# A change to a kernel

A Trainium2 kernel in raw Bass. Each change is traced through the code before it is run; then its result is given, and at the end why.

## The inputs

From the reference program:

~~~python
kernel_name = 'mk_adaln_d2_jaxref_r8_059e0f'
~~~

The reference program's inputs, by name, type and shape:

~~~text
L0_attn_x: float32 [1, 2048, 128]
L0_attn_norm_g: float32 [128]
L0_attn_norm_b: float32 [128]
L0_attn_qw: float32 [128, 128]
L0_attn_kw: float32 [128, 128]
L0_attn_vw: float32 [128, 128]
L0_attn_ow: float32 [128, 128]
L0_attn_ob: float32 [128]
L0_attn_ffn_norm_g: float32 [128]
L0_attn_ffn_norm_b: float32 [128]
L0_attn_w1: float32 [256, 128]
L0_attn_b1: float32 [256]
L0_attn_w2: float32 [128, 256]
L0_attn_b2: float32 [128]
L0_ffn_w_router: float32 [128, 8]
L0_ffn_w1: float32 [8, 128, 512]
L0_ffn_b1: float32 [8, 512]
L0_ffn_w2: float32 [8, 512, 128]
L0_ffn_b2: float32 [8, 128]
L0_c: float32 [1, 128]
L0_wmod: float32 [128, 768]
L1_attn_W_in: float32 [512, 128]
L1_attn_conv_w: float32 [256, 1, 4]
L1_attn_conv_b: float32 [256]
L1_attn_A_log: float32 [256, 16]
L1_attn_W_dt: float32 [256, 64]
L1_attn_b_dt: float32 [256]
L1_attn_W_B: float32 [16, 128]
L1_attn_W_C: float32 [16, 128]
L1_attn_W_out: float32 [128, 256]
L1_ffn_w_freq_real: float32 [128, 128]
L1_ffn_w_freq_imag: float32 [128, 128]
L1_ffn_bias: float32 [128]
L1_c: float32 [1, 128]
L1_wmod: float32 [128, 768]
~~~

## The kernel

This version passes the check below. Parts that the changes do not touch are left out, as marked.

~~~python
from contextlib import ExitStack
import numpy as np
import concourse.bass as bass
from concourse import mybir
ALU = mybir.AluOpType
ACT = mybir.ActivationFunctionType
AX = mybir.AxisListType
F32 = mybir.dt.float32
F32R = mybir.dt.float32r
BF16 = mybir.dt.bfloat16
P = 128
T = 2048
D = 128
TC = 512
NC = T // TC
NJ = TC // P
HEADS = 16
DH = D // HEADS
E = 8
HID = 512
NK = HID // P
NG = 6
NS = 16
DI = 256
ND = DI // P
TAPS = 4
RANK = 64
EPS = 1e-5
# ... lines 29 to 35 stand in the diff
COLS = ["norm_g", "norm_b", "ob", "ffn_g", "ffn_b", "b1_0", "b1_1", "b2", "conv_b0", "conv_b1",
        "b_dt0", "b_dt1", "c0", "c1", "gamma"]
COL = {n: i for i, n in enumerate(COLS)}
def build(nc, a, out):
    ctx = ExitStack()
    with ctx:
        def sb(name, shape, dt=F32):
            return ctx.enter_context(nc.sbuf_tensor(name, shape, dt))
        def ps(name):
            return ctx.enter_context(nc.psum_tensor(name, [P, TC], F32))
        def sem(name):
            return ctx.enter_context(nc.semaphore(name))
        cols = sb("cols", [P, len(COLS)])
        ident = sb("ident", [P, P])
        later = sb("later", [P, E, E + 1])
        sel = sb("sel", [96, 2 * NS], BF16)
        w_router = sb("w_router", [P, E])
# ... lines 53 to 58 left out
        w_cx = sb("w_cx", [P, ND, TAPS, P])
        w_dt = sb("w_dt", [P, ND, P])
        w_bc = sb("w_bc", [P, 96])
        w_out = sb("w_out", [P, ND, P])
        a_neg = sb("a_neg", [P, ND, NS])
# ... lines 64 to 110 left out
        qk_lo = sbe("qk_lo", [P, 4, TC], F32R)
        vp = sbe("vp", [P, TC])
        att_t = sbe("att_t", [P, TC])
        nrm = sbe("nrm", [P, 2 * NJ])
        rnm = sbe("rnm", [P, 2 * NJ])
        x3T = sbe("x3T", [P, 2, TC])
        S = sbe("S", [P, DH, TC])
        q2 = sbe("q2", [P, 2, TC])
        rb = sbe("rb", [P, 4, TC])
        w_mod = S[:, 0:3, :].rearrange("p a b -> p (a b)").rearrange("p (l n) -> p l n", l=2)
        Qsb = sbe("Qsb", [P, 4, TC])
        ln0_x = Qsb[:, :, :].rearrange("p a (j d) -> p (a j) d", d=D)
        ZA = sbe("ZA", [P, 2, TC])
        ZAs = sbe("ZAs", [P, 2, TC])
        h1 = sbe("h1", [P, 4, TC])
        w_e1 = sbe("w_e1", [P, E, HID])
        early.close()
# ... lines 128 to 133 stand in the diff
        lg = sb("lg", [P, NJ, E])
        ex = sb("ex", [P, NJ, E])
        pr = sb("pr", [P, NJ, E])
        s4 = sb("s4", [P, 3, NJ])
        rank = sb("rank", [P, NJ, E])
        dA = sb("dA", [P, 2 * 2 * ND, TC])
        Hs = sb("Hs", [P, 2 * ND, TC])
        Zev = sb("Zev", [P, 2 * ND, TC])
        Zod = sb("Zod", [P, ND, TC])
# ... lines 143 to 158 stand in the diff
        pO, pY0, pY1, pB = (ps(n) for n in ("pO", "pY0", "pY1", "pB"))
        pH01 = ctx.enter_context(nc.psum_tensor("pH01", [P, 2, TC], F32))
        pH0, pH1 = pH = [pH01[:, 0, :], pH01[:, 1, :]]
        pCT = ctx.enter_context(nc.psum_tensor("pCT", [P, 2, TC], F32))
        pC, pQ = pCT[:, 0, :], pCT[:, 1, :]
        pY = [pY0, pY1]
        pT = pH1
        pU = pCT
        def j4(ap):
            return ap.rearrange("p (j d) -> p j d", j=NJ)
        def half_of(t, c):
            return t[:, ND * (c % 2):ND * (c % 2) + ND, 0:WIDTHS[c]]
        def blocks(c):
            return WIDTHS[c] // P
        def rows_of(t, c):
            first = sum(WIDTHS[:c]) // P
            return t[:, first:first + blocks(c), :]
        def tokens(bank, c):
            return bank[:, 0:WIDTHS[c]].rearrange("p (j d) -> p j d", d=P)
        def alone(p):
            return p + AHEAD >= NL * E
        def col(n):
            return cols[:, COL[n]:COL[n] + 1]
        names = """ld_small ld_attn ld_ffn ld_moe ld_mam
            silu_c_ready mod_mm set_cb set_dve set_pool w_hi h2_hi h2_lo fr_mm fr_sb fft_mm fft_w exp_A neg_A
            ln_stats ln_rstd ln_xn ln_tr ln_evac conv_w
            gn_m gn_mm gn_v gn_r gn_ready xn_ready
            att_pick att_qkv att_sq att_hi att_lo att_ss att_nr att_r att_rb att_rbs att_vp
# ... lines 187 to 193 stand in the diff
        ld_x = [sem(f"ld_x{c}") for c in range(NC)]
        mam_c = [sem(f"mam_c{i}") for i in range(NCB)]
        NSM, NAT, NFF, NMO, NMA = 6, 2, 2, 5, 10
        c_rows = nc.dram_tensor("c_rows", (NL, NS, TC), F32).ap()
        block = ctx.enter_context(nc.Block())
        def later_stages():
            def between(p, o):
                c, at = p // NP, 2 * (p % NP) + o
                tail, front = c - 1, c + 1
                plan = []
                if 0 <= tail:
                    plan += [(2, "gate", tail), (2, "project", tail), (3, "ln_stats", tail), (4, "ln_apply", tail),
                             (5, "ln_turn", tail, 2), (6, "fft", tail)]
                if 0 < c + 3 < NL:
                    plan += [(12, "ln_stats", c + 3), (13, "ln_apply", c + 3), (13, "ln_turn", c + 3, 0)]
# ... lines 209 to 217 stand in the diff
            yield from [("route", 0), ("turn", 0), ("weigh", 0)]
            for p in range(-AHEAD, NL * NP):
                for o in range(2):
                    yield ("half", p, o)
                    yield from between(p, o)
            yield from [("total", NL * NP - 1), ("gate", NL - 1), ("project", NL - 1), ("ln_stats", NL - 1),
                        ("ln_apply", NL - 1), ("ln_turn", NL - 1, 2), ("fft", NL - 1)]
        turns = [(0, 0)] + [(k[0], c) for stage, c, *k in later_stages() if stage == "ln_turn"]
        E0, E1, E2 = ({c: NC + i + 1 for i, (which, c) in enumerate(turns) if which == n} for n in range(3))
        @block.sync
        def _(sp):
            sp.dma_start(cols[:, :], a["cols"]).then_inc(s["ld_small"], 16)
            xv = a["x"].rearrange("(c j p) d -> c p j d", c=NC, j=NJ)
            for c in range(NC):
                sp.dma_start(X[:, c * NJ:(c + 1) * NJ, :], xv[c]).then_inc(ld_x[c], 16)
                if c == 0:
                    sp.dma_start(ident[:, :], a["ident"]).then_inc(s["ld_small"], 16)
# ... lines 235 to 243 left out
            for n, t in (("w_in", w_in), ("w_dt", w_dt), ("w_bc", w_bc), ("w_out", w_out), ("a_log", a_neg),
                         ("w_freq", w_freq), ("conv_row", w_cx), ("part_row", part_row), ("later", later), ("dft", dft)):
                src = a[n].to_broadcast([P, ND, TAPS, P]) if n == "conv_row" else a[n]
# ... lines 247 to 251 left out
            for c in range(NL):
                w = WIDTHS[c]
                sp.wait_ge(s["mam_bcs"], c + 1)
                sp.dma_start(c_rows[c][:, 0:w], BCf[NS:2 * NS, c % 2, 0:w]).then_inc(s["mam_cd"], 16)
                sp.wait_ge(s["mam_cd"], 16 * (c + 1))
                for k in range(NP):
# ... lines 258 to 260 left out
                    rows = c_rows[c:c + 1, 2 * k:2 * k + 2, 0:w].to_broadcast([P, 2, w])
                    q = p % NCB
                    sp.dma_start(Crow[:, 2 * q:2 * q + 2, 0:w], rows).then_inc(mam_c[q], 16)
                if c:
                    store(c - 1)
            store(NL - 1)
            sp.wait_ge(s["out_done"], 16 * NL)
        @block.gpsimd
        def _(pool):
            chain = [0]
            def link(ins):
                ins.then_inc(s["pool_chain"], 1)
                chain[0] += 1
                pool.wait_ge(s["pool_chain"], chain[0])
            L = [0]
            def ln(c):
                J = blocks(c)
                pool.wait_ge(s["ln_stats"], L[0] + 1)
                pool.wait_ge(s["ln_xn"], L[0])
                pool.tensor_scalar(ln_nm[:, 0:J], ln_mv[:, 0:J, 0], -1.0, None, ALU.mult)
                link(pool.tensor_scalar(ln_ve[:, 0:J], ln_mv[:, 0:J, 1], EPS, None, ALU.add))
                link(pool.tensor_tensor(ln_rs[:, 0:J], ln_ve[:, 0:J], mhalf[:, 0:J], ALU.pow))
                pool.tensor_tensor(ln_nb[:, 0:J], ln_nm[:, 0:J], ln_rs[:, 0:J], ALU.mult).then_inc(s["ln_rstd"], 1)
                L[0] += 1
# ... lines 285 to 288 left out
            def output(p, o):
                m, w = 2 * p + o, WIDTHS[p // NP]
# ... lines 291 to 295 left out
                elif alone(p):
# ... lines 297 to 305 left out
                pool.tensor_tensor(Z, Hs[:, 2 * o:2 * o + 2, 0:w],
                                   Crow[:, 2 * (p % NCB) + o:2 * (p % NCB) + o + 1, 0:w].to_broadcast([P, ND, w]),
                                   ALU.mult).then_inc(s["mam_z"], 1)
                done["mam_z"] = m + 1
            def pair(p):
                h, w = slice(2 * (p % 2), 2 * (p % 2) + 2), WIDTHS[p // NP]
# ... lines 312 to 314 left out
                pool.tensor_tensor(ZS[:, h, 0:w], Zev[:, h, 0:w], Zod[:, :, 0:w], ALU.add).then_inc(s["mam_zs"], 1)
                done["mam_zs"] = p + 1
            link(pool.memset(mhalf[:, :], -0.5))
            pool.memset(ones[:, :], 1.0).then_inc(s["set_pool"], 1)
            for c in range(NC):
                jj = slice(c * NJ, (c + 1) * NJ)
                pool.wait_ge(s["ln_stats"], c + 1)
                link(pool.tensor_scalar(ln0_ve[:, jj], ln0_mv[:, jj, 1], EPS, None, ALU.add))
                pool.tensor_tensor(ln0_rs[:, jj], ln0_ve[:, jj], mhalf[:, :], ALU.pow).then_inc(s["ln_rstd"], 1)
            L[0] = NC
            gn(0)
            def expert_weights(q):
# ... lines 327 to 335 left out
                pool.tensor_tensor(w_e1l[:, part, :], w_e1[:, part, :], w_e1h[:, part, :].bitcast(F32),
                                   ALU.subtract).then_inc(s["set_pool"], 1)
# ... lines 338 to 342 left out
            for d in range(ND):
                pool.tensor_tensor(w_cx[:, d, :, :], w_cx[:, d, :, :], w_in[:, d:d + 1, :].to_broadcast([P, TAPS, P]),
                                   ALU.mult).then_inc(s["conv_w"], 1)
            for c in range(NC):
                for r in range(NR):
# ... lines 348 to 357 left out
                    pool.tensor_tensor(ZAs[:, R % 2, :], ZA[:, 0, :], ZA[:, 1, :], ALU.add).then_inc(s["att_zs"], 1)
                if c < NC // 2:
                    expert_weights(c)
            gn(1)
            ln(0)
            for q in range(NC // 2, NC):
                expert_weights(q)
            pool.tensor_tensor(w_out[:, :, :], w_out[:, :, :], gates[:, 2:3, :].to_broadcast([P, ND, P]),
                               ALU.mult).then_inc(s["set_pool"], 1)
            for stage, c, *k in later_stages():
                if stage == "ln_stats":
                    ln(c)
                elif stage == "half":
                    p, o = c, k[0]
                    if p >= 0:
                        output(p, o)
                        if o and not alone(p):
                            pair(p)
                elif stage == "rows":
# ... lines 377 to 382 stand in the diff
                    link(pool.tensor_tensor(st[32:64, :], bc[32:64, :], st[32:64, :], ALU.subtract))
                    link(pool.tensor_tensor(P1[64:96, 0:w], bc[64:96, :], st[64:96, :], ALU.subtract))
                    link(pool.tensor_tensor(bc[64:96, :], bc[64:96, :], st[64:96, :], ALU.subtract))
                    pool.tensor_tensor(st[64:96, :], bc[64:96, :], P1[64:96, 0:w], ALU.subtract).then_inc(s["mam_st"], 1)
                    pool.wait_ge(s["mam_st"], c + 1)
                elif stage == "route":
                    w = WIDTHS[c]
                    pool.wait_ge(s["h2_hi"], c + 1)
                    pool.wait_ge(s["ln_evac"], E0[c])
                    if c >= 2:
# ... lines 393 to 408 stand in the diff
                        pool.wait_ge(s["out_done"], 16 * c)
                    J = blocks(c)
                    pool.tensor_tensor(outb[:, 0:J, :], rows_of(X, c), bias_row[:, None, :].to_broadcast([P, J, D]),
                                       ALU.add).then_inc(s["fft_b"], 1)
        @block.vector
        def _(vec):
            chain = [0]
            L = [0]
            def link(ins):
                ins.then_inc(s["vec_chain"], 1)
                chain[0] += 1
                vec.wait_ge(s["vec_chain"], chain[0])
            def sig(ins, name, count):
                ins.then_inc(s[name], 1)
                vec.wait_ge(s[name], count)
            def ln_stats(c):
                Xc = rows_of(X, c)
                vec.wait_ge(s["ln_rstd"], L[0])
                L[0] += 1
                for j in range(blocks(c)):
                    ins = vec.bn_stats(ln_st[:, j, :], Xc[:, j, :])
                link(ins)
                for j in range(blocks(c)):
                    ins = vec.bn_aggr(ln_mv[:, j, :], ln_st[:, j, :])
                ins.then_inc(s["ln_stats"], 1)
            def gn(g, gamma, beta):
                link(vec.bn_aggr(gn_mv[:, :], gn_st[:, :, :].rearrange("p c k -> p (c k)")))
                vec.tensor_copy(gn_me[:, 0:1], gn_mv[:, 0:1])
                vec.scalar_tensor_tensor(gn_me[:, 1:2], gn_mv[:, 0:1], gn_mv[:, 0:1], gn_mv[:, 1:2],
                                         ALU.mult, ALU.add).then_inc(s["gn_m"], 1)
                vec.wait_ge(s["gn_mm"], g + 1)
                link(vec.tensor_copy(gn_g[:, :], pO[:, 0:2]))
                link(vec.scalar_tensor_tensor(gn_ve[:, :], gn_g[:, 0:1], gn_g[:, 0:1], gn_g[:, 1:2],
                                              ALU.mult, ALU.subtract))
                vec.tensor_scalar(gn_ve[:, :], gn_ve[:, :], -1.0, EPS, ALU.mult, ALU.add).then_inc(s["gn_v"], 1)
                vec.wait_ge(s["gn_r"], g + 1)
                link(vec.tensor_tensor(gn_sb[:, 0:1], gn_rs[:, :], col(gamma), ALU.mult))
                link(vec.scalar_tensor_tensor(gn_sb[:, 1:2], gn_g[:, 0:1], gn_sb[:, 0:1], col(beta),
                                              ALU.mult, ALU.subtract))
                vec.tensor_scalar(gn_sb[:, 1:2], gn_sb[:, 1:2], -1.0, None, ALU.mult).then_inc(s["gn_ready"], 1)
            def ln0_stats(c):
# ... lines 450 to 452 left out
                link(ins)
                for j in range(c * NJ, (c + 1) * NJ):
                    ins = vec.bn_aggr(ln0_mv[:, j, :], ln0_st[:, j, :])
                ins.then_inc(s["ln_stats"], 1)
            def modulation(l):
                vec.wait_ge(s["mod_mm"], 2 * l + 2)
                vec.tensor_copy(mods[:, 4 * l:4 * l + 4], [pT, pB][l][:, 0:4])
                link(vec.tensor_copy(gates[:, 2 * l:2 * l + 2, :], [pO, pY0][l][:, 0:256].rearrange("p (g d) -> p g d", g=2)))
                mc = mods[:, 4 * l:4 * l + 4].rearrange("p (a b) -> p a b", b=2)[:, :, 1]
                vec.tensor_scalar(mc, mc, 1.0, None, ALU.add).then_inc(s["set_dve"], 1)
            def clamp_gates():
                link(vec.tensor_scalar(gate_t[:, :, :], gates[:, :, :], 0.0, 2.0, ALU.is_ge, ALU.mult))
                link(vec.scalar_tensor_tensor(gates[:, :, :], gates[:, :, :], -1.0, gates[:, :, :], ALU.mult, ALU.max))
                link(vec.tensor_scalar(gates[:, :, :], gates[:, :, :], 0.25, None, ALU.max))
                link(vec.scalar_tensor_tensor(gates[:, :, :], gate_t[:, :, :], -1.0, gates[:, :, :], ALU.add, ALU.mult))
# ... lines 468 to 476 left out
            for c in range(NC):
                vec.wait_ge(s["ln_rstd"], c + 1)
                vec.wait_ge(s["ln_stats"], c + 1)
                for j in range(c * NJ, (c + 1) * NJ):
                    ins = vec.tensor_scalar(ln0_x[:, j, :], X[:, j, :], ln0_mv[:, j, 0:1], ln0_rs[:, j:j + 1],
                                            ALU.subtract, ALU.mult)
                ins.then_inc(s["ln_xn"], 1)
            L[0] = NC
# ... lines 485 to 488 left out
            link(ins)
            gn(0, "norm_g", "norm_b")
            def qk_parts(c):
                for k in range(2):
                    vec.wait_ge(s["att_hi"], 2 * c + k + 1)
                    vec.wait_ge(s["att_sq"], 2 * c + k + 1)
                    vec.tensor_tensor(qk_lo[:, 2 * (c % 2) + k, :], pY[k][:, :], qk_hi[:, 2 * (c % 2) + k, :].bitcast(F32),
                                      ALU.subtract).then_inc(s["att_lo"], 1)
            def norms(c):
                vec.wait_ge(s["att_nr"], c + 1)
                link(vec.tensor_scalar(nrm[:, :], nrm[:, :], 1e-12, None, ALU.max))
                vec.reciprocal(rnm[:, :], nrm[:, :]).then_inc(s["att_r"], 1)
            def values(c):
                vec.wait_ge(s["att_qkv"], 3 * c + 3)
                vec.wait_ge(s["att_rbs"], 2 * c + 2)
                sig(vec.tensor_tensor(vp[:, :], pB[:, :], rb[:, 2 * (c % 2) + 1, :], ALU.mult), "att_vp", c + 1)
            def finish(c):
                vec.wait_ge(s["att_ow"], NR * (c + 1))
                link(vec.scalar_tensor_tensor(att_t[:, :], pO[:, :], float(1.0 / np.sqrt(DH)), rb[:, 2 * (c % 2), :],
                                              ALU.mult, ALU.mult))
                sig(vec.scalar_tensor_tensor(hT[:, c, :], att_t[:, :], col("ob"), hT[:, c, :], ALU.add, ALU.add),
                    "att_x2", c + 1)
                link(vec.bn_stats(gn_st[:, c, :], hT[:, c, :]))
# ... lines 512 to 519 left out
            for c in range(NC):
                for r in range(NR):
# ... lines 522 to 524 left out
                    for o in range(2):
                        i = 2 * r + o
                        vec.wait_ge(s["att_kb"], 2 * R + o + 1)
                        sig(vec.tensor_tensor(pH[o][:, :], pH[o][:, :], vp[:, :], ALU.mult), "att_u", 2 * R + o + 1)
                        sig(vec.tensor_tensor_scan(S[:, i, :], col("gamma").to_broadcast([P, TC]), pH[o][:, :],
                                                   S[:, i, TC - 1:TC] if c else 0.0, ALU.mult, ALU.add),
# ... lines 531 to 539 left out
            vec.tensor_copy(g_freq[:, 1, :], pH1[:, 0:P]).then_inc(s["fr_sb"], 1)
# ... lines 541 to 546 left out
            def ffn_x1(c):
                vec.wait_ge(s["ffn_tok"], c + 1)
                Xc = X[:, c * NJ:(c + 1) * NJ, :]
                sig(vec.tensor_tensor(Xc, Xc, j4([pB, pC][c % 2][:, :]), ALU.add), "ffn_x1", c + 1)
            for c in range(NC):
# ... lines 552 to 554 left out
                vec.scalar_tensor_tensor(x3T[:, c % 2, :], pY[c % 2][:, :], col("b2"), hT[:, c, :], ALU.add,
                                         ALU.add).then_inc(s["ffn_x3"], 1)
                if c:
                    ffn_x1(c - 1)
                if c == 1:
                    ln_stats(0)
            ffn_x1(NC - 1)
            def route(c):
# ... lines 563 to 568 left out
                link(vec.tensor_reduce(mx, logits, AX.X, ALU.max))
                vec.tensor_tensor(lg[:, 0:J, :], logits, over(mx), ALU.subtract).then_inc(s["moe_lg"], 1)
                vec.wait_ge(s["moe_ex"], c + 1)
                link(vec.tensor_reduce(sm, ex[:, 0:J, :], AX.X, ALU.add))
                link(vec.reciprocal(rs, sm))
                link(vec.tensor_tensor(pr[:, 0:J, :], ex[:, 0:J, :], over(rs), ALU.mult))
                full = [P, J, E, E]
                G, M = cmp_[:, 0, 0:J, :, :], cmp_[:, 1, 0:J, :, :]
                link(vec.tensor_tensor(G, pr[:, 0:J, None, :].to_broadcast(full), pr[:, 0:J, :, None].to_broadcast(full), ALU.is_gt))
                link(vec.tensor_tensor(M, G, later[:, None, :, 0:E].to_broadcast(full), ALU.mult))
                link(vec.tensor_tensor(G, M, M.rearrange("p t i j -> p t j i"), ALU.subtract))
                link(vec.tensor_reduce(rank[:, 0:J, :], G, AX.X, ALU.add))
                link(vec.tensor_tensor(rank[:, 0:J, :], rank[:, 0:J, :], later[:, None, :, E].to_broadcast([P, J, E]), ALU.is_lt))
                sig(vec.tensor_tensor(wts[:, c % 2, 0:J * E].rearrange("p (t e) -> p t e", e=E), rank[:, 0:J, :], pr[:, 0:J, :],
                                      ALU.mult), "moe_w", c + 1)
            def weigh(c):
                vec.wait_ge(s["moe_bias"], c + 1)
                Xc = rows_of(X, c)
                sig(vec.tensor_tensor(Xc, Xc, tokens(pT, c), ALU.add), "moe_xb", c + 1)
            def moe_acc(g):
                c, e = divmod(g, E)
                vec.wait_ge(s["moe_g2"], NK * (g + 1))
                for j in range(blocks(c)):
                    Xj = rows_of(X, c)[:, j, :]
                    ins = vec.scalar_tensor_tensor(Xj, pO[:, j * P:(j + 1) * P], wts[:, c % 2, j * E + e:j * E + e + 1], Xj,
                                                   ALU.mult, ALU.add)
# ... lines 595 to 602 stand in the diff
                m = 2 * p + o
                if p >= 0:
                    c, k = divmod(p, NP)
                    n, w = 2 * k + o, WIDTHS[c]
                    vec.wait_ge(s["mam_bB"], m + 1)
                    vec.tensor_tensor(pU[:, :, 0:w], half_of(u, c), pB[:, None, 0:w].to_broadcast([P, ND, w]),
                                      ALU.mult).then_inc(s["mam_ub"], 1)
                if o == 0 and 0 <= p + AHEAD - 2 < NL * E:
                    moe_acc(p + AHEAD - 2)
                if p < 0:
                    return
                vec.wait_ge(s["mam_ub"], m + 1)
                vec.wait_ge(s["mam_dA"], ND * (m + 1))
                if m >= 2:
                    vec.wait_ge(s["mam_z"], m - 1)
                for d in range(ND):
                    vec.tensor_tensor_scan(Hs[:, 2 * o + d, 0:w], dA[:, 4 * (p % 2) + 2 * o + d, 0:w], pU[:, d, 0:w],
                                           HL[:, d, n:n + 1] if c else 0.0, ALU.mult, ALU.add).then_inc(s["mam_sc"], 1)
                vec.wait_ge(s["mam_sc"], 2 * m + 2)
                if c + 1 < NL:
                    vec.tensor_reduce(HL[:, :, n], Hs[:, 2 * o:2 * o + 2, w - 1:w], AX.X, ALU.max)
            def gate(c):
                vec.wait_ge(s["mam_y"], NS // 2 * (c + 1))
                for d in range(ND):
                    vec.tensor_tensor(y2[:, d, 0:WIDTHS[c]], pY[d][:, 0:WIDTHS[c]], half_of(gz, c)[:, d, :], ALU.mult).then_inc(s["mam_y2"], 1)
            def project(c):
                vec.wait_ge(s["mam_o"], c + 1)
                Xc = rows_of(X, c)
                sig(vec.tensor_tensor(Xc, Xc, tokens(pT, c), ALU.add), "mam_x", c + 1)
            def fft(c):
# ... lines 633 to 635 left out
                sig(vec.tensor_tensor(ob, tokens(pT, c), ob, ALU.add), "fft_x", c + 1)
            vec.memset(h3T[:, 0:HALO], 0.0).then_inc(s["mam_hist"], 1)
            for stage, c, *k in later_stages():
                if stage == "ln_stats":
                    ln_stats(c)
                elif stage == "half":
                    half(c, *k)
                elif stage in ("route", "weigh", "step", "gate", "project", "fft"):
                    {"route": route, "weigh": weigh, "step": step, "gate": gate, "project": project,
                     "fft": fft}[stage](c)
        @block.scalar
        def _(act):
            chain = [0]
            L = [0]
            A = [NC]
            def link(ins):
                ins.then_inc(s["act_chain"], 1)
                chain[0] += 1
                act.wait_ge(s["act_chain"], chain[0])
# ... lines 655 to 659 left out
            nc.scalar.activation(silu_c[:, :], cols[:, COL["c0"]:COL["c0"] + 2], ACT.Silu).then_inc(s["silu_c_ready"], 1)
            def ln_apply(c):
                act.wait_ge(s["ln_rstd"], A[0] + 1)
                act.wait_ge(s["ln_tr"], A[0])
                for j in range(blocks(c)):
                    ins = nc.scalar.activation(ln_x[:, j, :], rows_of(X, c)[:, j, :], ACT.Identity,
                                               bias=ln_nb[:, j:j + 1], scale=ln_rs[:, j:j + 1])
                ins.then_inc(s["ln_xn"], 1)
                A[0] += 1
            def ln(dest, c, m, high=None):
                act.wait_ge(s["ln_tr"], L[0] + 1)
                w = WIDTHS[c]
                if high is not None:
                    nc.scalar.activation(high, pT[:, 0:w], ACT.Identity, bias=mods[:, m:m + 1],
                                         scale=mods[:, m + 1:m + 2]).then_inc(s["h2_hi"], 1)
                nc.scalar.activation(dest, pT[:, 0:w], ACT.Identity, bias=mods[:, m:m + 1],
                                     scale=mods[:, m + 1:m + 2]).then_inc(s["ln_evac"], 1)
                L[0] += 1
            act.wait_ge(s["set_dve"], 1)
            for c in range(NC):
                act.wait_ge(s["ln_tr"], c + 1)
                nc.scalar.activation(hT[:, c, :], pCT[:, c % 2, :], ACT.Identity, bias=mods[:, 0:1],
                                     scale=mods[:, 1:2]).then_inc(s["ln_evac"], 1)
            L[0] = NC
            def xn_of(k, c):
# ... lines 685 to 687 left out
                nc.scalar.activation(xn[:, c % 2, :], hT[:, c, :], ACT.Identity, bias=gn_sb[:, 1:2],
                                     scale=gn_sb[:, 0:1]).then_inc(s["xn_ready"], 1)
# ... lines 690 to 726 left out
            nc.scalar.activation(a_neg[:, :, :], a_neg[:, :, :], ACT.Exp).then_inc(s["exp_A"], 1)
            act.wait_ge(s["set_dve"], 3)
            xn_of(1, 0)
            for c in range(NC):
                if c + 1 < NC:
                    xn_of(1, c + 1)
                for m in range(2):
                    act.wait_ge(s["ffn_h"], 2 * c + m + 1)
                    if c >= 2:
                        act.wait_ge(s["ffn_o"], c - 1)
                    nc.scalar.activation(h1[:, 2 * (c % 2) + m, :], pH[m][:, :], ACT.Silu,
                                         bias=col(f"b1_{m}")).then_inc(s["ffn_silu"], 1)
                if c == 3:
                    ln_apply(0)
                    ln(h2T[:, 0:WIDTHS[0]], 0, 2, h2h[:, 0, 0:WIDTHS[0]])
            def route(c):
                act.wait_ge(s["moe_lg"], c + 1)
                nc.scalar.activation(ex[:, 0:blocks(c), :], lg[:, 0:blocks(c), :], ACT.Exp).then_inc(s["moe_ex"], 1)
            def turn(c):
                act.wait_ge(s["moe_wt"], c + 1)
                nc.scalar.copy(wT[:, :], pT[:, P:2 * P]).then_inc(s["moe_wts"], 1)
            def x_part(c, d):
                w = WIDTHS[c]
# ... lines 750 to 756 stand in the diff
                w = WIDTHS[c]
                act.wait_ge(s["mam_bc"], c + 1)
                if c >= 2:
                    act.wait_ge(s["mam_cd"], 16 * (c - 1))
                nc.scalar.copy(BCf[:, c % 2, 0:w], pT[0:96, 0:w]).then_inc(s["mam_bcs"], 1)
                act.wait_ge(s["mam_bcs"], c + 1)
# ... lines 763 to 785 stand in the diff
                    e, w = g % E, WIDTHS[g // E]
                    act.wait_ge(s["moe_h"], n + 1)
                    if n >= NG:
                        act.wait_ge(s["moe_g2"], n - NG + 1)
                    nc.scalar.activation(gel[:, n % NG, 0:w], pH[n % 2][:, 0:w], ACT.Gelu_apprx_tanh,
                                         bias=b_e1[:, NK * e + k:NK * e + k + 1]).then_inc(s["moe_g"], 1)
# ... lines 792 to 798 stand in the diff
                    n = 2 * k + r // 2
                    nc.scalar.activation(dA[:, 4 * (p % 2) + r, 0:WIDTHS[c]], half_of(dt, c)[:, r % 2, :], ACT.Exp,
                                         scale=a_neg[:, r % 2, n:n + 1]).then_inc(s["mam_dA"], 1)
            def half(p, o):
                nxt = p + 1 if 0 <= p + 1 < NL * NP else None
                if p + AHEAD < NL * E:
                    hidden(p + AHEAD, (2 * o, 2 * o + 1))
                if nxt is not None and o == (nxt % NP == 0):
                    decays(nxt)
            for stage, c, *k in later_stages():
                if stage == "ln_apply":
                    ln_apply(c)
                elif stage == "ln_turn":
# ... lines 812 to 820 stand in the diff
            L = [0]
            held = {}
            def use(bank, free, count):
                if bank in held:
                    pe.wait_ge(s[held[bank][0]], held[bank][1])
                held[bank] = (free, count)
            def ln(c):
                use(1, "ln_evac", L[0] + 1)
                pe.wait_ge(s["ln_xn"], L[0] + 1)
                for j in range(blocks(c)):
                    ins = nc.tensor.transpose(pT[:, j * P:(j + 1) * P], ln_x[:, j, :], ident[:, :])
                ins.then_inc(s["ln_tr"], 1)
                L[0] += 1
            def gn(g):
                pe.wait_ge(s["gn_m"], g + 1)
                mm(pO[:, 0:2], group_avg[:, :], gn_me[:, :], start=True, stop=True).then_inc(s["gn_mm"], 1)
            pe.wait_ge(s["ld_small"], 16 * NSM)
            pe.wait_ge(s["set_cb"], 2)
            for l in range(2):
                def wm(k):
                    return w_mod[:, l, k * P:(k + 1) * P]
                for i, k in enumerate((0, 1, 3, 4)):
                    mm([pT, pB][l][:, i:i + 1], wm(k), silu_c[:, l:l + 1], start=True, stop=True)
                for i, k in enumerate((2, 5)):
                    ins = mm([pO, pY0][l][:, i * P:(i + 1) * P], silu_cb[:, l, :], wm(k), start=True, stop=True)
# ... lines 846 to 855 left out
            L[0] = NC
# ... lines 857 to 861 left out
            def qkv(c):
# ... lines 863 to 865 left out
                for k in range(2):
                    mm(pY[k][:, :], w_qkv[:, k, :], xn[:, c % 2, :], start=True, stop=True).then_inc(s["att_qkv"], 1)
            def v_part(c):
                if c:
                    pe.wait_ge(s["att_vp"], c)
                mm(pB[:, :], w_qkv[:, 2, :], xn[:, c % 2, :], start=True, stop=True).then_inc(s["att_qkv"], 1)
            def norms(c):
# ... lines 873 to 875 left out
                for k in range(2):
                    for j in range(NJ):
                        ins = mm(pY1[:, k * NJ + j:k * NJ + j + 1], q2[:, k, j * P:(j + 1) * P], ones[:, 0:1],
                                 start=True, stop=True)
                ins.then_inc(s["att_ss"], 1)
            def spread(c):
                pe.wait_ge(s["att_r"], c + 1)
                for k in range(2):
                    for j in range(NJ):
                        r = rnm[:, k * NJ + j:k * NJ + j + 1].to_broadcast([P, P])
                        ins = mm(pY[k][:, j * P:(j + 1) * P], r, ident[:, :], start=True, stop=True)
                    ins.then_inc(s["att_rb"], 1)
            def replicate(bank, c, k, i):
                mm(bank, pick[:, i, :], qk_hi[:, 2 * (c % 2) + k, :], start=True, stop=False)
                return mm(bank, pick[:, i, :], qk_lo[:, 2 * (c % 2) + k, :], start=False, stop=True)
            def out_part(R):
# ... lines 892 to 895 left out
                mm(pO[:, :], w_o[:, :], ZAs[:, R % 2, :], start=(r == 0), stop=(r == NR - 1)).then_inc(s["att_ow"], 1)
            def k_row(R, o):
# ... lines 898 to 904 left out
                replicate(pH[o], c, 1, 2 * r + o).then_inc(s["att_kb"], 1)
            for stage in (qkv, norms, spread):
                stage(0)
# ... lines 908 to 924 left out
            for k in range(2):
                mm(pH[k][:, 0:P], w_freq[:, k, :], dft[:, 0, :], start=True, stop=False)
                mm(pH[k][:, 0:P], w_freq[:, 1 - k, :], dft[:, 1 + k, :], start=False, stop=True).then_inc(s["fr_mm"], 1)
            out_part(NR * NC - 2)
            pe.wait_ge(s["fr_sb"], 2)
            mm(pH0[:, 0:P], g_freq[:, 0, :], dft[:, 0, :], start=True, stop=False)
            mm(pH0[:, 0:P], g_freq[:, 1, :], dft[:, 2, :], start=False, stop=True).then_inc(s["fft_mm"], 1)
# ... lines 932 to 934 left out
            def ffn_tok(c):
# ... lines 936 to 938 left out
                for j in range(NJ):
                    ins = mm([pB, pC][c % 2][:, j * P:(j + 1) * P], x3T[:, c % 2, j * P:(j + 1) * P], diag_ga[:, :],
                             start=True, stop=True)
                ins.then_inc(s["ffn_tok"], 1)
            for c in range(NC):
                pe.wait_ge(s["xn_ready"], NC + c + 1)
                for m in range(2):
                    if c:
                        pe.wait_ge(s["ffn_silu"], 2 * c + m - 1)
                    elif m == 0:
                        pe.wait_ge(s["fft_w"], 1)
                    mm(pH[m][:, :], w_f1[:, m, :], xn[:, c % 2, :], start=True, stop=True).then_inc(s["ffn_h"], 1)
                if c:
                    ffn_tok(c - 1)
                for m in range(2):
# ... lines 954 to 956 left out
                    ins = mm(pY[c % 2][:, :], w_f2[:, m, :], h1[:, 2 * (c % 2) + m, :], start=(m == 0), stop=(m == 1))
# ... lines 958 to 960 left out
            def route(c):
# ... lines 962 to 965 left out
                use(1, "moe_w", c + 1)
                for j in range(blocks(c)):
                    ins = mm(pT[:, j * E:(j + 1) * E], h[:, j * P:(j + 1) * P], w_router[:, :], start=True, stop=True)
                ins.then_inc(s["moe_rt"], 1)
            def turn(c):
                use(1, "moe_wts", c + 1)
                nc.tensor.transpose(pT[:, P:2 * P], wts[:, c % 2, :], ident[:, :]).then_inc(s["moe_wt"], 1)
            def weigh(c):
                use(1, "moe_xb", c + 1)
                for j in range(blocks(c)):
                    ins = mm(pT[:, j * P:(j + 1) * P], wT[:, :], b_e2[:, j, :], start=True, stop=True)
                ins.then_inc(s["moe_bias"], 1)
            def up(g, k):
                n = NK * g + k
                use(n % 2, "moe_g", n + 1)
                c, part, w = g // E % 2, slice(k * P, (k + 1) * P), WIDTHS[g // E]
                if k == 0 and g % E == 0:
                    pe.wait_ge(s["h2_lo"], g // E + 1)
                if k == 0 and g < E and g % (E // NC) == 0:
                    pe.wait_ge(s["set_pool"], 5 + 2 * (g // (E // NC)))
                mm(pH[n % 2][:, 0:w], w_e1h[:, g % E, part], h2h[:, c, 0:w], start=True, stop=False)
                mm(pH[n % 2][:, 0:w], w_e1h[:, g % E, part], h2l[:, c, 0:w], start=False, stop=False)
                mm(pH[n % 2][:, 0:w], w_e1l[:, g % E, part], h2h[:, c, 0:w], start=False, stop=True).then_inc(s["moe_h"], 1)
            def down(g, k):
                n = NK * g + k
                if k == 0 and g:
                    pe.wait_ge(s["moe_acc"], g)
                pe.wait_ge(s["moe_g"], n + 1)
                J = blocks(g // E)
                for j in range(J):
                    ins = mm(pO[:, j * P:(j + 1) * P], gel[:, n % NG, j * P:(j + 1) * P], w_e2[:, NK * (g % E) + k, :],
                             start=(k == 0 and j == 0), stop=(k == NK - 1 and j == J - 1), skip_group_check=True)
                ins.then_inc(s["moe_g2"], 1)
            def half(p, o):
# ... lines 1000 to 1010 stand in the diff
                    down(g - 1, 2 * o + 1)
            def x_part(c, d):
                w = WIDTHS[c]
                pe.wait_ge(s["ln_evac"], E1[c])
# ... lines 1015 to 1023 stand in the diff
                mm(pT[0:96, 0:WIDTHS[c]], w_bc[:, :], h4T[:, 0:WIDTHS[c]], start=True, stop=True).then_inc(s["mam_bc"], 1)
# ... lines 1025 to 1031 stand in the diff
                    use(d, "mam_gz", 2 * c + d + 1)
                    mm(pH[d][:, 0:WIDTHS[c]], w_in[:, ND + d, :], h4T[:, 0:WIDTHS[c]], start=True, stop=True).then_inc(s["mam_zp"], 1)
            def row_b(m):
                c, n = divmod(m, NS)
                w = WIDTHS[c]
                if n == 0:
                    pe.wait_ge(s["mam_st"], c + 1)
                if m:
                    pe.wait_ge(s["mam_ub"], m)
                mm(pB[:, 0:w], sel[:, n:n + 1].to_broadcast([96, P]), ST[:, c % 2, 0:w], start=True, stop=True).then_inc(s["mam_bB"], 1)
            def total(p):
                c, k = divmod(p, NP)
                if k == 0 and c:
                    pe.wait_ge(s["mam_y2"], 2 * c)
                h, w = 2 * (p % 2), WIDTHS[c]
                if alone(p):
                    for o, Z in ((0, Zev), (1, ZS)):
                        pe.wait_ge(s["mam_z"], 2 * p + o + 1)
                        for d in range(ND):
                            ins = mm(pY[d][:, 0:w], ident[:, :], Z[:, h + d, 0:w], start=(k == 0 and o == 0),
                                     stop=(k == NP - 1 and o == 1))
                else:
                    pe.wait_ge(s["mam_zs"], p + 1)
                    for d in range(ND):
                        ins = mm(pY[d][:, 0:w], ident[:, :], ZS[:, h + d, 0:w], start=(k == 0), stop=(k == NP - 1))
                ins.then_inc(s["mam_y"], 1)
            def project(c):
# ... lines 1059 to 1061 left out
                use(1, "mam_x", c + 1)
                for j in range(blocks(c)):
                    for d in range(ND):
                        ins = mm(pT[:, j * P:(j + 1) * P], y2[:, d, j * P:(j + 1) * P], w_out[:, d, :],
                                 start=(d == 0), stop=(d == 1))
                ins.then_inc(s["mam_o"], 1)
            def fft(c):
                use(1, "fft_x", c + 1)
                pe.wait_ge(s["ln_evac"], E2[c])
                for j in range(blocks(c)):
                    ins = mm(pT[:, j * P:(j + 1) * P], h4T[:, j * P:(j + 1) * P], w_fft[:, :], start=True, stop=True)
                ins.then_inc(s["fft_o"], 1)
            for stage, c, *k in later_stages():
                if stage == "ln_turn":
                    ln(c)
                elif stage == "half":
                    half(c, *k)
                elif stage in ("route", "turn", "weigh", "x_part", "rows", "dt_part", "z_part", "total", "project", "fft"):
                    {"route": route, "turn": turn, "weigh": weigh, "x_part": x_part, "rows": rows, "dt_part": dt_part,
                     "z_part": z_part, "total": total, "project": project, "fft": fft}[stage](c, *k)
def constants():
    n = np.arange(D)
    turn = 2 * np.pi * (np.outer(n, n) % D) / D
    dft = np.stack([np.cos(turn), np.sin(turn), -np.sin(turn)], 1).astype(np.float32)
# ... lines 1086 to 1093 left out
def kernel(**inputs):
# ... lines 1095 to 1100 left out
    def rows(w, n):
# ... lines 1102 to 1111 left out
    conv = v["L1_attn_conv_w"][:, 0, :].reshape(ND, P, TAPS).transpose(0, 2, 1)
# ... lines 1113 to 1118 left out
    arrays = {
# ... lines 1120 to 1122 left out
        "w_f1": tiles(v["L0_attn_w1"].T, 2), "w_f2": rows(v["L0_attn_w2"].T, 2),
# ... lines 1124 to 1127 left out
        "w_in": tiles(v["L1_attn_W_in"].T, 4), "w_dt": tiles(w_dt, ND),
        "w_bc": np.concatenate([bc, bc, bc], 1), "w_out": rows(v["L1_attn_W_out"].T, ND),
        "a_log": rows(v["L1_attn_A_log"], ND),
# ... lines 1131 to 1142 left out
~~~

## The check

Each version is built for the chip and then run in the instruction-level simulator with its race detector on. The run must end, and the outputs must be finite and agree with the reference within bounds. A version can fail by a data race, a semaphore race, a deadlock, NaN or inf, wrong values, a read of memory that it has not written, or a refusal by the build. The simulator fills memory that was never written with NaN and refuses most reads of bytes that still belong to an earlier tile.

## Change 1, to the kernel above

~~~diff
--- before.py
+++ after.py
@@ -29,7 +29,7 @@
 NP = NS // 2
 NR = DH // 2
 NCB = 4
-AHEAD = 13
+AHEAD = 12
 HALO = TAPS - 1
 WIDTHS = [512, 512, 512, 512]
 NL = len(WIDTHS)
@@ -128,6 +128,7 @@
         h2T = sb("h2T", [P, TC])
         h2h = sb("h2h", [P, 2, TC], F32R)
         h2l = sb("h2l", [P, 2, TC], F32R)
+        cmp_ = sb("cmp", [P, TC])[:, :].rearrange("p (k t i j) -> p k t i j", k=2, t=NJ, i=E)
         h3T = sb("h3T", [P, HALO + TC])
         h4T = h3T[:, HALO:HALO + TC]
         gel = sb("gel", [P, NG, TC])
@@ -143,16 +144,12 @@
         ZS = sb("ZS", [P, 2 * ND, TC])
         Crow = sb("Crow", [P, 2 * NCB, TC])
         BCf = sb("BCf", [96, 2, TC])
-        exd = sb("exd", [P, ND, TC])
-        lnd = sb("lnd", [P, ND, TC])
-        y2 = exd
-        wx = sb("wx", [P, ND, TC])
+        y2 = sb("y2", [P, ND, TC])
         gz = sb("gz", [P, 2 * ND, TC])
         xc = sb("xc", [P, ND, TC])
         dt = sb("dt", [P, 2 * ND, TC])
         u = sb("u", [P, 2 * ND, TC])
-        cmp_ = lnd[:, 1, :].rearrange("p (k t i j) -> p k t i j", k=2, t=NJ, i=E)
-        P1 = wx[0:96, 0, 0:TC // 2].bitcast(BF16)
+        P1 = y2[0:96, 0, 0:TC // 2].bitcast(BF16)
         ST = sb("ST", [96, 2, TC], BF16)
         HL = sb("HL", [P, ND, NS])
         outb = sb("outb", [P, NJ, D])
@@ -187,7 +184,7 @@
             att_kb att_qb att_qs att_u att_sc att_zo att_zs att_ow att_x2
             ffn_h ffn_silu ffn_o ffn_x3 ffn_tok ffn_x1
             moe_rt moe_lg moe_ex moe_w moe_wt moe_wts moe_bias moe_xb moe_h moe_g moe_g2 moe_acc
-            mam_hist mam_xp mam_zp mam_gz mam_dtp mam_bc mam_bcs mam_xc mam_v mam_ab mam_ex mam_ln mam_l1 mam_dt mam_u
+            mam_hist mam_xp mam_zp mam_gz mam_dtp mam_bc mam_bcs mam_xc mam_dt mam_u
             mam_st0 mam_st mam_cd mam_bB mam_ub mam_dA mam_sc mam_z mam_zs mam_y mam_y2 mam_o mam_x
             fft_o fft_b fft_x vec_chain act_chain pool_chain out_done""".split()
         s = {n: sem(n) for n in names}
@@ -209,9 +206,9 @@
                 if 0 < c + 2 < NL:
                     plan += [(0, "route", c + 2), (3, "turn", c + 2), (5, "weigh", c + 2)]
                 if 0 <= front < NL:
-                    plan += [(8, "ln_stats", front), (9, "ln_apply", front), (9, "ln_turn", front, 1), (9, "dt_part", front),
-                             (10, "soft", front), (10, "x_part", front, 0), (11, "rows", front), (11, "one", front),
-                             (12, "x_part", front, 1), (14, "z_part", front), (14, "step", front)]
+                    plan += [(10, "ln_stats", front), (11, "ln_apply", front), (11, "ln_turn", front, 1), (12, "rows", front),
+                             (12, "dt_part", front), (12, "x_part", front, 0), (14, "x_part", front, 1),
+                             (14, "z_part", front), (15, "step", front)]
                 for when, *stage in plan:
                     if when == at:
                         yield tuple(stage)
@@ -377,6 +374,7 @@
                     w = WIDTHS[c]
                     st, bc = ST[:, c % 2, 0:w], BCf[:, c % 2, 0:w]
                     pool.wait_ge(s["mam_st0"], c + 1)
+                    pool.wait_ge(s["ln_rstd"], L[0])
                     for name, count in done.items():
                         if count:
                             pool.wait_ge(s[name], count)
@@ -393,16 +391,6 @@
                         pool.wait_ge(s["moe_h"], NK * E * (c - 1))
                     pool.tensor_tensor(h2l[:, c % 2, 0:w], h2T[:, 0:w], h2h[:, c % 2, 0:w].bitcast(F32),
                                        ALU.subtract).then_inc(s["h2_lo"], 1)
-                elif stage == "one":
-                    w = WIDTHS[c]
-                    exd_, lnd_, wx_ = exd[:, :, 0:w], lnd[:, :, 0:w], wx[:, :, 0:w]
-                    pool.wait_ge(s["mam_ex"], c + 1)
-                    link(pool.tensor_scalar(wx_, exd_, 1.0, None, ALU.add))
-                    link(pool.tensor_scalar(wx_, wx_, -1.0, None, ALU.add))
-                    link(pool.tensor_tensor(wx_, wx_, exd_, ALU.subtract))
-                    pool.wait_ge(s["mam_ln"], c + 1)
-                    pool.tensor_tensor(lnd_, lnd_, wx_, ALU.subtract).then_inc(s["mam_l1"], 1)
-                    pool.wait_ge(s["mam_l1"], c + 1)
                 elif stage == "fft":
                     pool.wait_ge(s["mam_x"], c + 1)
                     if c:
@@ -595,8 +583,7 @@
                 sig(ins, "moe_acc", g + 1)
             def step(c):
                 d_ = half_of(dt, c)
-                vec.wait_ge(s["mam_l1"], c + 1)
-                sig(vec.scalar_tensor_tensor(d_, d_, 0.0, lnd[:, :, 0:WIDTHS[c]], ALU.max, ALU.add), "mam_dt", c + 1)
+                vec.wait_ge(s["mam_dt"], 2 * c + 2)
                 vec.wait_ge(s["mam_xc"], 2 * c + 2)
                 sig(vec.tensor_tensor(half_of(u, c), d_, xc[:, :, 0:WIDTHS[c]], ALU.mult), "mam_u", c + 1)
             def half(p, o):
@@ -750,7 +737,7 @@
                 act.wait_ge(s["mam_xp"], 2 * c + d + 1)
                 if c:
                     act.wait_ge(s["mam_u"], c)
-                nc.scalar.activation(xc[:, d, 0:w], pH[d][:, 0:w], ACT.Silu, bias=col(f"conv_b{d}")).then_inc(s["mam_xc"], 1)
+                nc.scalar.activation(xc[:, d, 0:w], pH1[:, 0:w], ACT.Silu, bias=col(f"conv_b{d}")).then_inc(s["mam_xc"], 1)
                 if d and c + 1 < NL:
                     nc.scalar.copy(h3T[:, 0:HALO], h3T[:, w:w + HALO]).then_inc(s["mam_hist"], 1)
             def rows(c):
@@ -763,23 +750,17 @@
                 nc.scalar.copy(ST[:, c % 2, 0:w], BCf[:, c % 2, 0:w]).then_inc(s["mam_st0"], 1)
             def dt_part(c):
                 v_ = half_of(dt, c)
+                if c >= 2:
+                    act.wait_ge(s["mam_u"], c - 1)
                 for d in range(ND):
                     act.wait_ge(s["mam_dtp"], 2 * c + d + 1)
-                    nc.scalar.activation(exd[:, d, 0:WIDTHS[c]], pH[d][:, 0:WIDTHS[c]], ACT.Abs,
-                                         bias=col(f"b_dt{d}")).then_inc(s["mam_ab"], 1)
-                    nc.scalar.activation(v_[:, d, :], pH[d][:, 0:WIDTHS[c]], ACT.Identity,
-                                         bias=col(f"b_dt{d}")).then_inc(s["mam_v"], 1)
+                    nc.scalar.activation(v_[:, d, :], pH[d][:, 0:WIDTHS[c]], ACT.Softplus,
+                                         bias=col(f"b_dt{d}")).then_inc(s["mam_dt"], 1)
             def z_part(c):
                 w = WIDTHS[c]
                 for d in range(ND):
                     act.wait_ge(s["mam_zp"], 2 * c + d + 1)
                     nc.scalar.activation(half_of(gz, c)[:, d, :], pH[d][:, 0:w], ACT.Silu).then_inc(s["mam_gz"], 1)
-            def soft(c):
-                exd_, lnd_ = exd[:, :, 0:WIDTHS[c]], lnd[:, :, 0:WIDTHS[c]]
-                act.wait_ge(s["mam_ab"], 2 * c + 2)
-                nc.scalar.activation(exd_, exd_, ACT.Exp, scale=-1.0).then_inc(s["mam_ex"], 1)
-                act.wait_ge(s["mam_ex"], c + 1)
-                nc.scalar.activation(lnd_, exd_, ACT.Ln, bias=1.0).then_inc(s["mam_ln"], 1)
             def hidden(g, ks):
                 for k in ks:
                     n = NK * g + k
@@ -792,7 +773,7 @@
             def decays(p):
                 c, k = divmod(p, NP)
                 if k == 0:
-                    act.wait_ge(s["mam_dt"], c + 1)
+                    act.wait_ge(s["mam_dt"], 2 * c + 2)
                 if p >= 2:
                     act.wait_ge(s["mam_sc"], 4 * (p - 1))
                 for r in range(4):
@@ -812,9 +793,9 @@
                     ln([h2T, h4T, h4T][k[0]][:, 0:WIDTHS[c]], c, 2 + 2 * k[0], None if k[0] else h2h[:, c % 2, 0:WIDTHS[c]])
                 elif stage == "half":
                     half(c, *k)
-                elif stage in ("route", "turn", "x_part", "rows", "dt_part", "z_part", "soft"):
+                elif stage in ("route", "turn", "x_part", "rows", "dt_part", "z_part"):
                     {"route": route, "turn": turn, "x_part": x_part, "rows": rows, "dt_part": dt_part,
-                     "z_part": z_part, "soft": soft}[stage](c, *k)
+                     "z_part": z_part}[stage](c, *k)
         @block.tensor
         def _(pe):
             mm = nc.tensor.matmul
@@ -1000,11 +981,12 @@
                 g = p + AHEAD
                 if g < NL * E:
                     up(g, 2 * o)
-                    up(g, 2 * o + 1)
                 if 0 <= 2 * p + o + 1 < NL * NS:
                     row_b(2 * p + o + 1)
                 if 0 < g <= NL * E:
                     down(g - 1, 2 * o)
+                if g < NL * E:
+                    up(g, 2 * o + 1)
                 if o and p > 0:
                     total(p - 1)
                 if 0 < g <= NL * E:
@@ -1015,9 +997,9 @@
                 pe.wait_ge(s["mam_hist"], c + 1)
                 if c == 0:
                     pe.wait_ge(s["conv_w"], ND)
-                use(d, "mam_xc", 2 * c + d + 1)
+                use(1, "mam_xc", 2 * c + d + 1)
                 for k in range(TAPS):
-                    ins = mm(pH[d][:, 0:w], w_cx[:, d, k, :], h3T[:, k:k + w], start=(k == 0), stop=(k == TAPS - 1))
+                    ins = mm(pH1[:, 0:w], w_cx[:, d, k, :], h3T[:, k:k + w], start=(k == 0), stop=(k == TAPS - 1))
                 ins.then_inc(s["mam_xp"], 1)
             def rows(c):
                 use(1, "mam_bcs", c + 1)
@@ -1025,7 +1007,7 @@
             def dt_part(c):
                 pe.wait_ge(s["ln_evac"], E1[c])
                 for d in range(ND):
-                    use(d, "mam_v", 2 * c + d + 1)
+                    use(d, "mam_dt", 2 * c + d + 1)
                     mm(pH[d][:, 0:WIDTHS[c]], w_dt[:, d, :], h4T[:, 0:WIDTHS[c]], start=True, stop=True).then_inc(s["mam_dtp"], 1)
             def z_part(c):
                 for d in range(ND):
~~~

### Trace

1. Hunks in order.
 - `AHEAD` 13 to 12: shifts `half`, `moe_acc`, `alone`.
 - `cmp_` becomes its own 2 KiB buffer after `h2l`.
 - `exd`, `lnd`, `wx` go; `y2` becomes its own buffer, and `P1` aliases `y2`.
 - Semaphores `mam_v mam_ab mam_ex mam_ln mam_l1` go.
 - Stage times: front `ln_stats` 8 to 10, turn to 11, `rows`/`dt_part`/`x_part` 0 to 12, `x_part` 1 and `z_part` at 14, `step` 15; `soft` and `one` go.
 - Pool `rows`: added wait on `ln_rstd`. Pool `one` removed.
 - Vector `step` waits `mam_dt` at 2c+2 and no longer writes `dt`.
 - Scalar: `x_part` reads `pH1`; `dt_part` is one `Softplus` signalling `mam_dt`, with a new `mam_u` wait; `soft` removed; `decays` waits 2c+2.
 - Tensor: `up(g, 2*o+1)` moves behind `down(g-1, 2*o)`; `x_part` uses bank 1 only; `dt_part` banks are freed by `mam_dt`.

2. `AHEAD` against the router. Does `ln_stats(front)` see every expert? Vector runs `moe_acc(p + AHEAD - 2)` in `half(p, 0)`. At time 10, p = 8c+5, so the last one is g = 8c+15 = 8(c+1)+7, the final expert of the front chunk. For c = -1, p = -3 gives g = 7; for c = 2, p = 21 gives g = 31. Before, p = 8c+4 with 11 gave the same number. `sig` makes vector wait for `moe_acc` before the stage runs. Closed exactly, with no slack.

3. Start and end of the loop. p starts at -12 with g = 0. Stage 12 of c = -2 falls at p = -10, so chunk 1 still gets `ln_stats`. `route(1)` is at p = -8, and `up(8)` is at p = -4. `down` last runs at p = 20 (g = 32) and `moe_acc(31)` at p = 21. `alone(p)` now starts at p = 20. The waits of `output` in the alone branch are left out; the printed `total` uses the same `alone(p)` as pool, so both sides agree.

4. `wts` and `h2h` reuse. `route(c+2)` rewrites `wts[c % 2]` at p = 8c, where `moe_acc` has reached 8c+10, past 8c+7. `ln_turn(c+3, 0)` rewrites `h2h[(c+1) % 2]` at p = 8c+6; `up(8c+15)`, its last reader, was at p = 8c+3, and scalar waits `ln_tr` from a later tensor instruction. The skill's tensor page states that matmuls complete in program order. Closed.

5. The reordered `up`. Could tensor block? In `half(p, 0)`: `up(g,0)`, `row_b(2p+1)`, `down(g-1,0)`, `up(g,1)`, then `down(g-1,1)`. `down(g-1,0)` waits `moe_acc >= g-1`, which is `moe_acc(p+10)`, run by vector in the same half after the multiply needing `mam_bB` 2p+1; that came from `row_b(2p)` in the previous half. `down` also waits `moe_g` of g-1, made a half-pair earlier. Scalar's `hidden` for n = 4g+3 waits `moe_g2` 4g-2, which `down(g-1,1)`, at the end of `half(p,0)`, supplies. For n = 4g+1 it waits 4g-4, supplied in the previous pair. No cycle.

6. `P1` in `y2`. Can pool write `P1` while tensor reads `y2` in `project(tail)`? Tail's `gate` and `project` are at 2; `rows` is at 12. Vector's `project` waits `mam_o`, and `ln_stats(front)` follows it on vector; pool's `ln(front)` waits `ln_stats`. Pool's `rows` comes after that wait in pool's order, and the added `ln_rstd` wait makes it follow `ln`'s completion. The tensor reads are therefore done.

7. The reverse: can `gate(0)` overwrite `P1` during `rows(1)`? `rows(1)` ends with `pool.wait_ge(s["mam_st"], c + 1)` at p = 6. `gate(0)` waits `mam_y` 8, needing `total(7)`, needing pool's `pair(7)`, issued after that wait. Later chunks repeat it, with pool's `output` in place of `pair` where `alone(p)` holds. `P1` partitions 64 to 96 are written before being read, with `link` between. Closed.

8. `dt`. Who writes before each reader? Scalar `Softplus` writes both `ND` slices and raises `mam_dt` to 2c+2. `step` and `decays` wait 2c+2, and no other printed line now increments it, so a count can be met only by ordered scalar instructions. Rewriting half c%2 at c = 2 waits `mam_u` 1, so `step(0)` has read it. `decays` of chunk 0 ran on scalar itself, and its results passed through `mam_sc`, which later scalar code waited for.

9. `decays(8(c+1))` sits in `half(8c+7, 1)`, now before `step` at 15. It needs only `dt`, written at 12. `u` is first needed in vector's `half(8c+8, 0)`, after `step`; vector waits `mam_u` by `sig`. `step` needs `mam_xc` 2c+2 from time 14. Closed.

10. Banks. `x_part` d = 0 and 1 share `pH1` = `pT`. `use(1, "mam_xc", ...)` first waits for the former holder, here `dt_part` d = 1 at `mam_dt` 2c+2. Then `ln_turn(c+3)` at 13 waits `mam_xc`. Scalar takes `rows`, `dt_part`, `x_part` in the same order as tensor. Bank 0 after `dt_part` is freed by `mam_dt` 2c+1, raised after the only reader. Halo: the scalar copy at 14 follows `mam_xp` of d = 1, and the next write of `h4T` is tail's turn at 5 of the next chunk, or where there is no tail yet, front's turn at 11.

11. Removed waits. `mam_l1` ordered pool's `one` with vector; both the buffers and the users go. `mam_v` and `mam_ab` guarded the bank reads; one activation replaces both. No printed line still names the deleted buffers or semaphores.

12. Placement. Net space falls: 12288 bytes go, 4096 + 2048 come. The buffers lie over `early` memory, so does the shift expose a reader? `cmp_` and the `h3T` memset come after `ffn_x1(NC - 1)`, whose `ffn_tok` wait follows all tensor reads of early tiles. Pool may still read `w_e1` for q = 2, 3; `w_e1` begins at least 69,696 bytes past the start of `qk_lo`, while `gel` ends about 26,600 bytes into the later region. Tiles reaching `w_e1` are first written from p = -3 or later, after `up(6, 0)` waited `set_pool` 11. Closed for the printed layout.

13. `Softplus`. Inputs are legal: PSUM in, SBUF fp32 out, a `[P, 1]` bias. The Trainium skill's list of functions ends in an ellipsis and does not say whether a shipped table set holds this one, nor whether its accuracy equals the old log1p form. A refusal remains possible but nothing printed shows it.

14. Weighing: no order, bank or count fails. The riskiest new access is `P1` over `y2`, closed by `pool.wait_ge(s["ln_rstd"], L[0])` behind the `ln_stats` wait. The forecast is a pass, with support for `Softplus` the main remaining doubt.

Verdict before the run: it passes the check (chance of passing: 69 in 100).

### Result

The version passed the check. It also gave the right result on a Trainium2 chip.

## Why change 1 passed

A near version failed with a data race:

~~~text
RaceCondition: Serialization hazard (Pool instruction with Q7 core 2 reading SBUF partitions 32-47 then Pool instruction with Q7 core 0 reading SBUF partitions 32-47): the earlier instruction is Pool instruction #80 and engine Pool is only synchronized with Pool instructions through #79 when the current instruction issues; two Q7 cores both reading, or both writing, the same 16 SBUF partitions at the same time can corrupt data and hang the Pool engine (seen on trn2 hardware). Make the Pool engine wait for the earlier instruction's completion before it issues the current one.
Earlier instruction:
[cut]
~~~

From that version to this one:

~~~diff
--- before.py
+++ after.py
@@ -375,4 +375,5 @@
                     st, bc = ST[:, c % 2, 0:w], BCf[:, c % 2, 0:w]
                     pool.wait_ge(s["mam_st0"], c + 1)
+                    pool.wait_ge(s["ln_rstd"], L[0])
                     for name, count in done.items():
                         if count:
~~~

The change moves `rows` from time 11 to 12. At that time `plan` lists `(12, "ln_stats", c + 3)` first, so Pool runs `ln(2)` directly before `rows(0)`, and `ln(3)` before `rows(1)`.

The last instruction of `ln`, `pool.tensor_tensor(ln_nb[:, 0:J], ...)`, is signalled on `ln_rstd` but not linked. Its operands start at partition 0, so core 2 serves 32-47. The first subtract of `rows` reads `bc[32:64, :]` and `st[32:64, :]`, where core 0 serves 32-47. The deciding rule is the message's: two Q7 cores must not both read the same 16 partitions at once. The skill's GPSIMD page adds that consecutive Pool instructions are no barrier.

`mam_st0` covers Pool's `ln` calls only as far as `ln(front)`, and the printed `ln` records nothing in `done`. The added `pool.wait_ge(s["ln_rstd"], L[0])` closes the gap: for `rows(0)`, `L[0]` is 4, plus `ln(0)`, `ln(1)`, `ln(0)`, `ln(2)`, hence 8.

The near version differs only by that line. Its message names core 2 then core 0 on 32-47 with instruction #80 unsynchronized; the pair is likely `ln(2)`'s `ln_nb` multiply and that first subtract. In the passing kernel before the change, `rows` at 11 preceded `ln(c + 3)` at 12, and the last earlier `ln`, of `front`, was covered through `mam_st0`.

The trace in hindsight. The forecast was right, but for an incomplete reason: no step tests two Q7 cores on the same partitions, the fault the near version shows.

Step 6 notes that the `ln_rstd` wait "makes it follow ln's completion", yet ties it to `y2` reuse. Step 14 is false: "closed by `pool.wait_ge(s["ln_rstd"], L[0])`". `P1` over `y2` is already ordered by `ln(front)`'s wait on `ln_stats`; the line guards `ln(c + 3)` before `rows`.

Step 5 is false in "made a half-pair earlier": `hidden(g - 1, (0, 1))` runs in `half(p - 1, 0)`, two halves before `down(g-1,0)`.

Step 10 is false in "Then `ln_turn(c+3)` at 13 waits `mam_xc`": `half(p, 1)` comes between, and its `up(g, 3)` takes bank 1 first (g is 10 or 18 there), so that `up` waits `mam_xc` and `ln_turn(c + 3)` waits `moe_g`. The bank is still ordered.

Step 11 is false in that `mam_ab` "guarded the bank reads": the tensor engine's `use(d, "mam_v", ...)` freed the bank, and `mam_ab` only held scalar's `soft` until `exd` was written.

The run settles step 13's doubt about `Softplus` and the placement that step 12 judged partly from left-out lines. Step 3 left the waits of the `alone` branch open; the pass settles them for this schedule.

To carry over. When a schedule change moves a Pool instruction whose operands start at a nonzero partition, list the Pool instructions now issued before it and check that a completion wait or an explicit drain covers each one in which another Q7 core reads the same 16 partitions that it reads, or writes the same 16 that it writes: even where both only read.
